# A change to a kernel

A Trainium2 kernel in Tile. Each change is traced through the code before it is run; then its result is given, and at the end why.

## The inputs

The reference program's inputs, by name, type and shape:

~~~text
x: float32 [4, 512, 256]
ctx_1024: float32 [4, 512, 256]
g_xattn: float32 [2]
g_ffn: float32 [2]
L0_xattn_wq: float32 [256, 256]
L0_xattn_bq: float32 [256]
L0_xattn_wk: float32 [256, 256]
L0_xattn_bk: float32 [256]
L0_xattn_wv: float32 [256, 256]
L0_xattn_bv: float32 [256]
L0_xattn_wo: float32 [256, 256]
L0_xattn_bo: float32 [256]
L0_xattn_pos_bias: float32 [512, 512]
L0_xattn_gamma: float32 [256]
L0_xattn_beta: float32 [256]
L0_xattn_w1: float32 [256, 1024]
L0_xattn_b1: float32 [1024]
L0_xattn_w2: float32 [1024, 256]
L0_xattn_b2: float32 [256]
L0_ffn_w_router: float32 [8, 256]
L0_ffn_w1_stack: float32 [8, 256, 256]
L0_ffn_w2_stack: float32 [8, 256, 256]
L0_ffn_ws1: float32 [512, 256]
L0_ffn_ws2: float32 [256, 512]
L1_xattn_Wq: float32 [256, 256]
L1_xattn_Wk: float32 [256, 256]
L1_xattn_Wv: float32 [256, 256]
L1_xattn_gru_wih: float32 [768, 256]
L1_xattn_gru_whh: float32 [768, 256]
L1_xattn_gru_bih: float32 [768]
L1_xattn_gru_bhh: float32 [768]
L1_xattn_slot_norm_w: float32 [256]
L1_xattn_input_norm_w: float32 [256]
L1_ffn_router_w: float32 [8, 256]
L1_ffn_gate_w: float32 [8, 256, 512]
L1_ffn_gate_b: float32 [8, 512]
L1_ffn_up_w: float32 [8, 256, 512]
L1_ffn_up_b: float32 [8, 512]
L1_ffn_down_w: float32 [8, 512, 256]
L1_ffn_down_b: float32 [8, 256]
~~~

## The kernel

This version passes the check below. Parts that the changes do not touch are left out, as marked.

~~~python
from contextlib import ExitStack
import concourse.bass as bass
import concourse.tile as tile
from concourse import mybir
from concourse.masks import make_identity
from concourse._compat import with_exitstack
FP = mybir.dt.float32
AF = mybir.ActivationFunctionType
ALU = mybir.AluOpType
AX = mybir.AxisListType
P = 128
B, T, D = 4, 512, 256
NT = T // P
ND = D // P
H = 1024
NH = H // P
E = 8
FS = 512
FF = 512
NFF = FF // P
WIN = 64
ITERS = 3
N = B * T
BLK = 256
KB = BLK // P
CAP = N
# ... lines 27 to 33 stand in the diff
FAR = 4 * N
AWAY = 4 * ROWS
I32 = mybir.dt.int32
ROW_VECS = ["bv", "bo", "gamma", "beta", "b2"]
ROW_W = len(ROW_VECS) * D + 4
COL_VECS = {
    "bq": 2, "bk": 2, "b1": NH, "snw": 2, "inw": 2, "bih": 6, "bhh": 6,
    "gate_b": E * NFF, "up_b": E * NFF,
}
COL_AT = {}
_at = 0
for _k, _n in COL_VECS.items():
    COL_AT[_k] = _at
    _at += _n
COL_W = _at
@with_exitstack
def flamingo_kernel(
    ctx: ExitStack, tc: tile.TileContext,
    x, cx, rows, cols, wqkvo, pos_bias, w1, w2,
    router0, w1_stack, w2_stack, ws1, ws2,
    wqkv1, wih, whh,
    router1, gate_w, up_w, down_w, down_b, out,
):
    nc = tc.nc
    PSUM = bass.MemoryType.PSUM
    const = ctx.enter_context(tc.tile_pool(name="const", bufs=1))
    wst = ctx.enter_context(tc.tile_pool(name="wst", bufs=5))
    small = ctx.enter_context(tc.tile_pool(name="small", bufs=4))
    ps_mm = ctx.enter_context(tc.tile_pool(name="ps_mm", bufs=4, space=PSUM))
    ps_tr = ctx.enter_context(tc.tile_pool(name="ps_tr", bufs=2, space=PSUM))
    ps_tok = ctx.enter_context(tc.tile_pool(name="ps_tok", bufs=2, space=PSUM))
    def mm_tile():
        return ps_mm.tile([P, T], FP, tag="mm", name="mm")
    def tr_tile():
        return ps_tr.tile([P, T], FP, tag="tr", name="tr")
    def tok_tile():
        return ps_tok.tile([P, 2, D], FP, tag="tok", name="tok")
    def chunked(w):
        return w.rearrange("(n p) f -> p n f", p=P)
    def load_w(name, *parts):
        n = sum(w.shape[0] // P for w in parts)
        f = parts[0].shape[1]
        t = wst.tile([P, n, f], FP, tag="w", name=name)
        at = 0
        for w in parts:
            k = w.shape[0] // P
            nc.sync.dma_start(out=t[:, at : at + k, :], in_=chunked(w))
            at += k
        return t
    xs, cs = [], []
    for b in range(B):
        xt = const.tile([P, NT, D], FP, tag=f"x{b}", name=f"x{b}")
        ct = const.tile([P, NT, D], FP, tag=f"c{b}", name=f"c{b}")
        xs.append(xt)
        cs.append(ct)
    def load_tokens(b):
        nc.sync.dma_start(out=xs[b], in_=chunked(x[b]))
        nc.sync.dma_start(out=cs[b], in_=chunked(cx[b]))
    half = NT // 2
    for g in range(2):
        part = slice(g * half, (g + 1) * half)
        nc.sync.dma_start(out=xs[0][:, part, :], in_=chunked(x[0])[:, part, :])
    nc.sync.dma_start(out=cs[0], in_=chunked(cx[0]))
    wqkvo_t = wst.tile([P, 4 * ND, D], FP, tag="w", name="wqkvo_t")
    for g in range(2):
        part = slice(g * 2 * ND, (g + 1) * 2 * ND)
        nc.sync.dma_start(out=wqkvo_t[:, part, :], in_=chunked(wqkvo)[:, part, :])
    col_t = const.tile([P, COL_W], FP, tag="cols", name="col_t")
    nc.scalar.dma_start(out=col_t, in_=cols)
    gcol = const.tile([P, 2, ND], FP, tag="gcol", name="gcol")
    row_t = const.tile([P, ROW_W], FP, tag="rows", name="row_t")
    ident = const.tile([P, P], FP, tag="ident", name="ident")
    make_identity(nc, ident)
    ones = const.tile([P, P], FP, tag="ones", name="ones")
    nc.gpsimd.memset(ones, 1.0)
# ... lines 109 to 123 left out
    def row_b(name, n=NT):
        return row(name).unsqueeze(1).to_broadcast([P, n, D])
# ... lines 126 to 149 left out
    full = iota("full", [[0, E], [BLK, E]], [P, E, E])
    slot = iota("slot", [[1, NBLK], [0, E]], [P, NBLK, E])
# ... lines 152 to 157 left out
    dram = ctx.enter_context(tc.tile_pool(name="dram", bufs=1, space=bass.MemoryType.DRAM))
    zero = const.tile([P, W1], FP, tag="zero", name="zero")
    nc.gpsimd.memset(zero, 0.0)
    sorted_x = dram.tile([ROWS, D], FP, tag="sorted_x", name="sorted_x")
    sorted_x1 = dram.tile([ROWS, W1], FP, tag="sorted_x1", name="sorted_x1")
    sorted_y = dram.tile([NBLK * BLK, D], FP, tag="sorted_y", name="sorted_y")
# ... lines 164 to 171 left out
    def clear(rows, width):
        for at, n in [(h, 1024) for h in range(0, E * CAP, 1024)] + [(E * CAP, BLK)]:
            nc.sync.dma_start(
                out=rows[at : at + n, :].rearrange("(p k) d -> p k d", p=P),
                in_=zero[:, :width].unsqueeze(1).to_broadcast([P, n // P, width]),
# ... lines 177 to 220 left out
    class Experts:
        def __init__(self, name, rows, rw, norm_eps, gate):
            self.name, self.rw, self.norm_eps, self.gate = name, rw, norm_eps, gate
            self.xs, self.ys = rows, sorted_y
# ... lines 225 to 236 left out
        def choose(self, lp):
# ... lines 238 to 243 left out
            def bc(a):
                return a.unsqueeze(2).to_broadcast(shape)
            def pick(hot, src, mx, tag):
                cand = s8(tag + "c")
                nc.vector.tensor_tensor(cand, src, bc(mx), ALU.is_equal)
                nc.vector.tensor_tensor(
                    cand, cand, rev.unsqueeze(1).to_broadcast(shape), ALU.mult
# ... lines 251 to 267 left out
            both = small.tile([P, NT + 1, E], FP, tag="both", name="both", bufs=2)
# ... lines 269 to 290 left out
            self.w.append(w)
            self.hots.append(hots)
            self.picked.append(both)
        def count(self):
# ... lines 295 to 297 left out
            for i in range(1, NT + 1):
                nc.tensor.matmul(
                    pp[:, i * E :], ones, flat[:, : (NT + 1 - i) * E],
# ... lines 301 to 303 left out
        def locate(self, pp):
            b = len(self.row)
            rows_at = small.tile([P, NT + 1, E], FP, tag="rows_at", name="rows_at", bufs=2)
            nc.vector.tensor_tensor(
                rows_at, pp.rearrange("p (a b) -> p a b", b=E),
                self.base.unsqueeze(1).to_broadcast([P, NT + 1, E]), ALU.add,
# ... lines 310 to 320 left out
            at = small.tile([P, 2 * NT], I32, tag="at", name="at", bufs=2)
            nc.vector.tensor_copy(at, row)
            self.row.append(row)
            return at
        def scatter(self, xn, at, tiles, last=False):
            for i in tiles:
                for k in range(2):
# ... lines 328 to 333 left out
                    tc.declare_no_dep(
                        ins.ins, group=self.name, reason="rows of other tokens"
                    )
                    tc.add_to_no_dep_group(self.name, ins.ins)
                    if last:
                        tc.declare_no_dep(ins.ins, group="early", reason="rows of full blocks")
# ... lines 340 to 347 left out
        def compare(self, n, op, name):
            more = small.tile([P, E, E], FP, tag="s88", name="more")
            nc.vector.tensor_tensor(more, n.unsqueeze(2).to_broadcast([P, E, E]), full, op)
            return self.sum8(more, name)
        def begun(self):
            return self.compare(self.rows_taken(), ALU.is_gt, "count")
        def upto(self, count):
            before = small.tile([P, E, E], FP, tag="s88", name="before")
            nc.vector.tensor_tensor(
                before, count.unsqueeze(1).to_broadcast([P, E, E]), upto, ALU.mult
            )
            return self.sum8(before, "ends")
        def plan(self, name, slots, ends, step, first=None):
            past = small.tile([P, NBLK, E], FP, tag="past", name="past", bufs=1)
            past = past[:, :slots, :]
            nc.vector.tensor_tensor(
                past, slot[:, :slots, :], ends.unsqueeze(1).to_broadcast([P, slots, E]), ALU.is_ge
# ... lines 365 to 367 left out
            nc.vector.tensor_tensor(
                past, past, step.unsqueeze(1).to_broadcast([P, slots, E]), ALU.mult
            )
            start = small.tile([P, NBLK], FP, tag="start", name="start", bufs=1)
# ... lines 372 to 374 left out
            if first is not None:
                nc.vector.tensor_scalar(start, start, first, None, ALU.add)
            nc.vector.tensor_scalar(start, start, float(BLK), None, ALU.mult)
            nc.vector.scalar_tensor_tensor(start, who, float(CAP), start, ALU.mult, ALU.add)
            tab = const.tile([P, 3, slots], I32, tag=f"tab{name}", name=f"tab{name}")
            nc.vector.tensor_copy(tab[:, 2, :], who)
            nc.vector.tensor_scalar(tab[:, 0, :], who, float(E - 1), None, ALU.min)
            nc.vector.tensor_scalar(tab[:, 1, :], start, float(ROWS - BLK), None, ALU.min)
            return tab, who
        def blocks(self):
            count = self.begun()
            ends = self.upto(count)
            self.tab, _ = self.plan(self.name, NBLK, ends, count)
            self.shift = shift = const.tile([P, E], FP, tag="shift", name="shift")
            nc.vector.tensor_tensor(shift, ends, count, ALU.subtract)
            nc.vector.scalar_tensor_tensor(
                shift, shift, float(BLK), region, ALU.mult, ALU.subtract
            )
        def place(self, b):
            shape = [P, 2 * NT, E]
            by = small.tile(shape, FP, tag="by", name="by", bufs=2)
            nc.vector.tensor_tensor(
                by, self.hots[b].rearrange("p k a b -> p (k a) b"),
                self.shift.unsqueeze(1).to_broadcast(shape), ALU.mult,
            )
            off = small.tile([P, 2 * NT], FP, tag="off", name="off", bufs=2)
            nc.vector.tensor_reduce(off, by, AX.X, ALU.add)
            back = const.tile([P, 2 * NT], I32, tag=f"back{b}", name=f"back{b}")
            nc.vector.tensor_tensor(back, off, self.row[b], ALU.add)
            self.back.append(back)
        def early(self):
            n = self.rows_taken()
            nc.vector.tensor_scalar(n, n, float(BLK), None, ALU.subtract)
            fulls = self.compare(n, ALU.is_ge, "count")
            ends = self.upto(fulls)
            taken = const.tile([P, E], FP, tag="taken", name="taken")
            nc.vector.tensor_tensor(taken, fulls, ends, ALU.subtract)
            nc.vector.tensor_scalar(taken, taken, float(EARLY), 0.0, ALU.add, ALU.max)
            nc.vector.tensor_tensor(taken, taken, fulls, ALU.min)
            self.taken = taken
            self.done = const.tile([P, E], FP, tag="done", name="done")
            nc.vector.scalar_tensor_tensor(
                self.done, taken, float(BLK), region, ALU.mult, ALU.add
            )
            return self.plan("early", EARLY, self.upto(taken), taken)
        def late(self):
            count = self.begun()
            left = small.tile([P, E], FP, tag="left", name="left")
            nc.vector.tensor_tensor(left, count, self.taken, ALU.subtract)
            step = small.tile([P, E], FP, tag="step", name="step")
            nc.vector.tensor_copy(step, count)
            nc.vector.tensor_tensor(
                step[:, : E - 1], step[:, : E - 1], self.taken[:, 1:], ALU.subtract
            )
            return self.plan(
                "late", NBLK - EARLY, self.upto(left), step, first=self.taken[:, 0:1]
            )
        def label_rows(self, xr, b):
            row = self.row[b]
            nc.vector.tensor_copy(xr[:, :, AT_2 + 1], row[:, :NT])
            nc.vector.tensor_tensor(
                xr[:, :, AT_DIFF + 1], row[:, NT:], row[:, :NT], ALU.subtract
            )
        def label(self, xr, b):
            hots, w = self.hots[b], self.w[b]
            nc.vector.tensor_copy(xr[:, :, AT_2], w[:, 1, :])
            nc.vector.tensor_tensor(xr[:, :, AT_DIFF], w[:, 0, :], w[:, 1, :], ALU.subtract)
            nc.vector.tensor_scalar(xr[:, :, AT_TOKEN], token, float(b * T), None, ALU.add)
            which = small.tile([P, 2, NT, E], FP, tag="which", name="which", bufs=2)
            for k in range(2):
                nc.vector.tensor_tensor(
                    which[:, k], hots[:, k], number.unsqueeze(1).to_broadcast([P, NT, E]),
                    ALU.mult,
                )
            nc.vector.tensor_reduce(xr[:, :, AT_2 + 2], which[:, 0], AX.X, ALU.add)
            second = small.tile([P, NT], FP, tag="second", name="second", bufs=2)
            nc.vector.tensor_reduce(second, which[:, 1], AX.X, ALU.add)
            nc.vector.tensor_tensor(
                xr[:, :, AT_DIFF + 2], second, xr[:, :, AT_2 + 2], ALU.subtract
            )
        def block(self, s, tab=None):
            tab = self.tab if tab is None else tab
            sp = [mybir.EngineType.SP]
            why = "a sum of eight zeros and ones, bounded by min"
            e = nc.values_load(
                tab[0:1, 0, s : s + 1], engines=sp, min_val=0, max_val=E - 1,
                skip_runtime_bounds_check_because=why,
            )
            at = nc.values_load(
                tab[0:1, 1, s : s + 1], engines=sp, min_val=0, max_val=ROWS - BLK,
# ... lines 465 to 470 stand in the diff
            return nc.sync.dma_start(out=xb, in_=self.rows(self.xs, at))
        def turn(self, pool, xb, evac=evac):
            tp = tr_tile()
            for c in range(ND):
                for k in range(KB):
                    at_c = c * BLK + k * P
                    nc.tensor.transpose(
                        tp[:, at_c : at_c + P], xb[:, k, c * P : (c + 1) * P], ident
                    )
            xT = pool.tile([P, ND, BLK], FP, tag="xT", name="xT")
            evac(xT.rearrange("p c t -> p (c t)"), tp)
            return xT
        def store(self, pool, s, op, evac=evac):
            yb = pool.tile([P, KB, D], FP, tag="yb", name="yb")
            evac(yb, op)
            nc.sync.dma_start(out=self.rows(self.ys, s * BLK), in_=yb)
        def gather(self, got, b, tiles):
            for n, i in enumerate(tiles):
                for k in range(2):
                    q = k * NT + i
                    nc.gpsimd.indirect_dma_start(
                        out=got[:, 2 * n + k, :], out_offset=None, in_=self.ys[:, :],
                        in_offset=bass.IndirectOffsetOnAxis(
                            ap=self.back[b][:, q : q + 1], axis=0
                        ),
                    )
        def combine(self, got, b, i, n):
            acc = xs[b][:, i, :]
            for k in range(2):
                nc.vector.scalar_tensor_tensor(
                    acc, got[:, 2 * n + k, :], self.w[b][:, k, i : i + 1], acc,
                    ALU.mult, ALU.add,
                )
    moe0 = Experts("moe0", sorted_x, rw0, 0.0, tg[:, 2:3])
    moe1 = Experts("moe1", sorted_x1, rw1, 1e-9, tg[:, 3:4])
    in_order = {
        mybir.EngineType.PE, mybir.EngineType.DVE, mybir.EngineType.Activation,
        mybir.EngineType.SP,
    }
    bp1 = ctx.enter_context(tc.tile_pool(name="b1", bufs=1))
    bp2 = ctx.enter_context(tc.tile_pool(name="b2", bufs=2))
    st_a = ExitStack()
    ap = st_a.enter_context(tc.tile_pool(name="a1", bufs=1))
    ap2 = st_a.enter_context(tc.tile_pool(name="a2", bufs=2))
    st_o = ExitStack()
    st_o.enter_context(tc.manual_schedule(engines=in_order))
    pw = ap.tile([P, NT, T], FP, tag="h1T", name="pw", bufs=2)
    for i in range(NT):
        js = slice(max(i - 1, 0) * P, min(i + 2, NT) * P)
        nc.sync.dma_start(out=pw[:, i, js], in_=chunked(pos_bias)[:, i, js])
    nc.sync.dma_start(out=row_t, in_=rows.partition_broadcast(P))
    load_tokens(1)
    for k, v in enumerate(("gamma", "beta")):
        i = ROW_VECS.index(v) * D
        nc.sync.dma_start(out=gcol[:, k, :], in_=rows[i : i + D].rearrange("(c p) -> p c", p=P))
    w1_t = load_w("w1_t", w1)
    w2_t = load_w("w2_t", w2)
    load_tokens(2)
    ws = wst.tile([P, 2 * ND, FS], FP, tag="w", name="ws")
    ws_t = ws[:, :ND, :]
    ws2_t = ws[:, ND:, :].rearrange("p n (m d) -> p (n m) d", d=D)
    nc.sync.dma_start(out=ws_t, in_=chunked(ws1))
    nc.sync.dma_start(out=ws2_t, in_=chunked(ws2))
    nc.sync.dma_start(out=rw0, in_=chunked(router0))
    load_tokens(3)
    nc.sync.dma_start(out=wqkv1_t, in_=chunked(wqkv1))
    nc.sync.dma_start(out=rw1, in_=chunked(router1))
    clear(sorted_x, D)
    act, dve, pool = nc.scalar.copy, nc.vector.tensor_copy, nc.gpsimd
    A = [{} for _ in range(B)]
    TILES = range(NT)
    EDGE = 2 * P
    def wq(c, o):
        return feat(wqkvo_t, c, o)
    def wk(c, o):
        return feat(wqkvo_t, ND + c, o)
    def wv(c):
        return wqkvo_t[:, 2 * ND + c, :]
    def wo(c):
        return wqkvo_t[:, 3 * ND + c, :]
    class Norm:
        def __init__(self, tag):
            self.st = small.tile([P, NT, 6], FP, tag=f"st{tag}", name="st", bufs=2)
            self.mv = small.tile([P, NT, 2], FP, tag=f"mv{tag}", name="mv", bufs=2)
            self.ve = small.tile([P, NT], FP, tag=f"ve{tag}", name="ve", bufs=2)
            self.rs = small.tile([P, NT], FP, tag=f"rs{tag}", name="rs", bufs=2)
        def stats(self, src, tiles=TILES):
            for i in tiles:
                nc.vector.bn_stats(self.st[:, i, :], src[:, i, :])
                nc.vector.bn_aggr(self.mv[:, i, :], self.st[:, i, :])
        def power(self, part=slice(0, NT)):
            nc.vector.tensor_scalar(
                self.ve[:, part], self.mv[:, part, 1], 1.0, 1e-5, ALU.mult, ALU.add
            )
            pool.tensor_tensor(self.rs[:, part], self.ve[:, part], mhalf[:, part], ALU.pow)
        def apply(self, dst, src, tiles=TILES):
            for i in tiles:
                nc.vector.tensor_scalar(
                    dst[:, i, :], src[:, i, :], self.mv[:, i, 0:1], self.rs[:, i : i + 1],
                    ALU.subtract, ALU.mult,
                )
    ew = [ap.tile([P, 3, EDGE + 2], FP, tag=f"ew{h}", name=f"ew{h}") for h in range(2)]
    base = ap.tile([P, T], FP, tag="base", name="base")
    nm = small.tile([P, NT], FP, tag="nm", name="nm")
    far = small.tile([P, NT], FP, tag="far", name="far")
    def near(i):
        return slice(max(i - 1, 0) * P, min(i + 2, NT) * P)
    def window_max():
        for i in TILES:
            js = near(i)
            at = js.start - (i - 1) * P
            pool.tensor_tensor(
                pw[:, i, js], pw[:, i, js], inside[:, at : at + js.stop - js.start], ALU.mult
            )
            nc.vector.tensor_reduce(nm[:, i : i + 1], pw[:, i, js], AX.X, ALU.max, negate=True)
    def window_exp():
        for i in TILES:
            nc.scalar.activation(
                pw[:, i, near(i)], pw[:, i, near(i)], AF.Exp, bias=nm[:, i : i + 1]
            )
        nc.scalar.activation(far, nm, AF.Exp)
    def window_turn():
        def turned(*pairs):
            tp = tr_tile()
            for k, (i, j) in enumerate(pairs):
                nc.tensor.transpose(
                    tp[:, k * P : (k + 1) * P], pw[:, i, j * P : (j + 1) * P], ident
                )
            return tp
        def both(tp):
            return tp.rearrange("p (j t) -> p j t", j=2)
        act(ew[0][:, 0:2, :EDGE], both(turned((0, 0), (1, 0), (0, 1), (1, 1))))
        dve(ew[1][:, 1:3, :EDGE], both(turned((2, 2), (3, 2), (2, 3), (3, 3))))
        tp = turned((1, 2), (2, 1))
        act(ew[0][:, 2, P:EDGE], tp[:, :P])
        act(ew[1][:, 0, :P], tp[:, P : 2 * P])
        tp = tr_tile()
        for i in TILES:
            nc.tensor.transpose(
                tp[:, i * P : (i + 1) * P], far[:, i : i + 1].to_broadcast([P, P]), ident
            )
        dve(base, tp)
    mixed = [const.tile([P, D], FP, tag=f"mix{k}", name="mixed") for k in range(3)]
    def mix_rows():
        nc.scalar.activation(tg, row_t[:, ROW_W - 4 :], AF.Tanh)
        pool.tensor_tensor(mixed[2], row("beta"), row("b2"), ALU.add)
        for k, v in enumerate(("gamma", "beta")):
            pool.tensor_scalar(mixed[k], row(v), tg[:, 0:1], None, ALU.mult)
    def spread(v):
        return v.unsqueeze(1).to_broadcast([P, NT, D])
    def in_stats(b, tiles=TILES):
# ... lines 622 to 627 left out
    def in_apply(b, tiles=TILES, eng=pool):
# ... lines 629 to 718 left out
    def attend(b, behind=()):
# ... lines 720 to 740 left out
        for fn, of in behind:
            fn(*of)
# ... lines 743 to 774 left out
    def ff_in(b, **between):
        a = A[b]
        a["h1T"] = []
        for fc in range(NH):
            if fc % 4 == 0:
                a["h1T"].append(ap.tile([P, NH // 2, T], FP, tag="h1T", name="h1T", bufs=2))
# ... lines 781 to 783 left out
            for fn, of in between.get(f"f{fc}", ()):
                fn(*of)
# ... lines 786 to 803 left out
    def out_apply(b, tiles=TILES):
# ... lines 805 to 824 left out
    def moe_turn(b):
# ... lines 826 to 828 left out
        a["lp"] = moe0.logits(a["xnT"])
    def moe_choose(b):
        moe0.choose(A[b]["lp"])
    def moe_count(b):
        A[b]["pp"] = moe0.count()
    def moe_locate(b):
        a = A[b]
        moe0.scatter(a["xn"], moe0.locate(a["pp"]), TILES)
# ... lines 837 to 840 left out
    def shared_in(b, **between):
        a = A[b]
        hs = a["hs"] = bp1.tile([P, FS // P, T], FP, tag="hs", name="hs")
        for f in range(FS // P):
# ... lines 845 to 847 left out
            for fn, of in between.get(f"f{f}", ()):
                fn(*of)
# ... lines 850 to 963 left out
    def product_turn():
        both = []
        for at in (0, ND):
# ... lines 967 to 975 left out
            both.append(w)
# ... lines 977 to 987 left out
            tp = tr_tile()
            for i in TILES:
                nc.tensor.transpose(
                    tp[:, i * P : (i + 1) * P], cs[b][:, i, c * P : (c + 1) * P], ident
                )
            if c == 0:
                nc.vector.tensor_scalar(pT[:, c, :], tp, col("inw", c), None, ALU.mult)
            else:
                nc.scalar.activation(pT[:, c, :], tp, AF.Copy, scale=col("inw", c))
        return pT
    def ctx_keys(b, pT):
        kT = kpool.tile([P, ND, T], FP, tag=f"kT{b}", name=f"kT{b}")
        for o in range(ND):
            kp = mm_tile()
            project(kp, [(feat(wkq, c, o), pT[:, c, :]) for c in range(ND)])
            if o == 0:
                nc.vector.tensor_scalar(kT[:, o, :], kp, col("snw", o), None, ALU.mult)
            else:
                nc.scalar.activation(kT[:, o, :], kp, AF.Copy, scale=col("snw", o))
        kTs.append(kT)
    def ctx_values(b, pT):
        for g in range(NT // 2):
            vp = tok_tile()
            for k in range(2):
                project(
                    vp[:, k, :],
                    [
                        (tokens(pT, c, 2 * g + k), wqkv1_t[:, 2 * ND + c, :])
                        for c in range(ND)
                    ],
                )
            (act, dve)[g](cs[b][:, 2 * g : 2 * g + 2, :], vp)
    moe_turn(3)
    moe_choose(3)
    shared_in(3)
    moe_count(3)
    moe_locate(3)
    nat = product_turn()
    shared_out(3, 0)
    moe0.blocks()
    shared_out(3, 1)
    wkq = product(*nat)
    p0 = ctx_turn(0)
    ctx_keys(0, p0)
    ctx_values(0, p0)
    class Block:
        def __init__(self, s):
            self.s = s
            e, self.at = moe0.block(s)
            self.w = wst.tile([P, 2 * ND, D], FP, tag="w", name="w0")
            for h, src in enumerate((w1_stack, w2_stack)):
                nc.sync.dma_start(
                    out=self.w[:, h * ND : (h + 1) * ND, :],
                    in_=chunked(src[bass.ds(e * D, D), :]),
                )
        def rows(self):
            self.xb = ep2.tile([P, KB, D], FP, tag="xb", name="xb")
            moe0.fetch(self.xb, self.at)
        def turn(self):
            self.xT = moe0.turn(ep2, self.xb, act)
        def up(self):
            he = self.he = ep2.tile([P, ND, BLK], FP, tag="he", name="he")
            hp = mm_tile().rearrange("p (f t) -> p f t", f=ND)
            for f in range(ND):
                project(
                    hp[:, f, :],
                    [(feat(self.w, c, f), self.xT[:, c, :]) for c in range(ND)],
                )
            relu2(bp2, he.rearrange("p f t -> p (f t)"), hp.rearrange("p f t -> p (f t)"))
        def down(self):
            op = tok_tile()
            for k in range(KB):
                project(
                    op[:, k, :],
                    [(tokens(self.he, f, k), self.w[:, ND + f, :]) for f in range(ND)],
# ... lines 1063 to 1081 stand in the diff
            ctx_norm(s // 4)
# ... lines 1083 to 1095 stand in the diff
        cp2 = st_c.enter_context(tc.tile_pool(name="c2", bufs=2))
        scale = float(D) ** -0.5
        hTs = []
        G = {}
        def c0g(b):
            if b:
                moe0.place(b)
            if b == 0:
                got = [bp1.tile([P, 2 * NT, D], FP, tag="hs", name="got")]
            else:
                pool, tag = (bp2, "xn") if b == 1 else (cp2, "xr")
                got = [pool.tile([P, NT, D], FP, tag=tag, name="got") for _ in range(2)]
            n = NT // len(got)
            for h, t in enumerate(got):
                moe0.gather(t, b, range(h * n, (h + 1) * n))
            G[b] = [(got[i // n], i % n) for i in range(NT)], Norm("0")
        def c0x(b, i):
            (got, n), norm = G[b][0][i], G[b][1]
            moe0.combine(got, b, i, n)
            norm.stats(xs[b], [i])
            if i == NT - 1:
                norm.power()
        def c0s(b):
            s0 = bp1.tile([P, NT, D], FP, tag="xnT", name="s0")
            G[b][1].apply(s0, xs[b])
            hT = cp.tile([P, ND, T], FP, tag=f"hT{b}", name=f"hT{b}")
            transpose_tokens(hT, s0)
            hTs.append(hT)
        C, S = {}, {}
        def c1a(b):
            c1a1(b)
            c1a2(b)
        def c1a1(b):
            hT = hTs[b]
            sq = const.tile([P, ND, T], FP, tag="rows", name="sq")
            nc.scalar.activation(sq, hT, AF.Square)
            nc.gpsimd.tensor_tensor(sq[:, 0, :], sq[:, 0, :], sq[:, 1, :], ALU.add)
            S[b] = sq
        def c1a2(b):
            sq = S[b]
            sp = tok_tile().rearrange("p a b -> p (a b)")[:, :NT]
            for i in range(NT):
                project(sp[:, i : i + 1], [(tokens(sq, 0, i), ones[:, 0:1])])
            rs = small.tile([P, NT], FP, tag="rs", name="rs")
            rsqrt4(rs, sp, 1.0 / D, 1e-6)
            S[b] = rs
        def c1b(b):
            hT, rs = hTs[b], S[b]
            bp = tr_tile()
            for i in range(NT):
                nc.tensor.transpose(
                    bp[:, i * P : (i + 1) * P], rs[:, i : i + 1].to_broadcast([P, P]), ident
                )
            sn = cp2.tile([P, ND, T], FP, tag="sn", name="sn")
            for c in range(ND):
                nc.vector.tensor_tensor(sn[:, c, :], hT[:, c, :], bp, ALU.mult)
            S[b] = sn
        def c1s(b):
            kT, v, sn = kTs[b], cs[b], S.pop(b)
            ex = cp2.tile([P, NT, T], FP, tag="ex", name="ex")
            vs = cp2.tile([P, NT, D + 1], FP, tag="vs", name="vs")
            def divide(j, se):
                nc.vector.reciprocal(vs[:, j, D : D + 1], se)
                nc.vector.tensor_scalar(
                    vs[:, j, 0:D], v[:, j, :], vs[:, j, D : D + 1], None, ALU.mult
                )
            sums = []
            for j in range(NT):
                scp = mm_tile()
                project(scp, [(tokens(kT, c, j), sn[:, c, :]) for c in range(ND)])
                nb = small.tile([P, 1], FP, tag="nb", name="nb")
                nc.vector.tensor_reduce(nb, scp, AX.X, ALU.max)
                nc.vector.tensor_scalar(nb, nb, -scale, None, ALU.mult)
                se = small.tile([P, 1], FP, tag="se", name="se")
                nc.scalar.activation(
                    ex[:, j, :], scp, AF.Exp, bias=nb, scale=scale, accum_out=se
                )
                sums.append(se)
# ... lines 1174 to 1179 left out
        def c1u1(b, behind=None):
            ex, vs = C[b]
            u = bp1.tile([P, NT, D], FP, tag="xnT", name="u")
            for i in range(NT):
                up = tok_tile().rearrange("p a b -> p (a b)")[:, : D + 1]
                project(up, [(tokens(ex, j, i), vs[:, j, :]) for j in range(NT)])
                rd = small.tile([P, 1], FP, tag="rd", name="rd")
                nc.vector.tensor_scalar(rd, up[:, D : D + 1], 1e-6, None, ALU.add)
                nc.vector.reciprocal(rd, rd)
                nc.scalar.activation(u[:, i, :], up[:, 0:D], AF.Copy, scale=rd)
# ... lines 1190 to 1196 left out
        def c2(b, mix=nc.gpsimd, **between):
            hT, uT = hTs[b], C.pop(b)
            xg = [(wih_t, c, uT[:, c, :]) for c in range(ND)]
            hg = [(whh_t, c, hT[:, c, :]) for c in range(ND)]
            rz = bp1.tile([P, 4, T], FP, tag="hs", name="rz")
            for g in range(4):
# ... lines 1203 to 1205 left out
                for fn, of in between.get(f"g{g}", ()):
                    fn(of)
# ... lines 1208 to 1213 left out
            for o in range(ND):
# ... lines 1215 to 1224 left out
                news.append(n)
                if o:
                    update(o - 1)
            for fn, of in between.get("end", ()):
                fn(of)
# ... lines 1230 to 1269 left out
        def d0b2(b):
            xr, xnT = R[b]
            R[b] = xr, moe1.logits(xnT)
        def d0b3(b):
            xr, lp = R[b]
            moe1.choose(lp)
            moe1.label(xr, b)
        def d0c1(b):
            R[b] = R[b][0], moe1.count()
        def d0c2(b):
            xr, pp = R[b]
            R[b] = xr, moe1.locate(pp)
            moe1.label_rows(xr, b)
        def d0c3(b, tiles=range(NT)):
            moe1.scatter(*R[b], tiles, b >= EARLY_B)
        class Job:
            def __init__(self, turn, s, plan, early):
                self.turn, self.s, self.early = turn, s, early
                self.tab, whos = plan
                self.who = whos[:, s : s + 1]
            def loads(self, rows_last=False):
                turn = self.turn
                e, self.at = moe1.block(self.s, self.tab)
                pool, tag = [(const, "x0"), (const, "x1"), (const, "x2"), (const, "rows")][turn % 4]
                self.xb = pool.tile([P, KB, W1], FP, tag=tag, name="xb")
                self.gu = wst.tile([P, 2 * ND, FF], FP, tag="w", name="gu")
                self.dn = const.tile([P, NFF, D], FP, tag=f"c{turn % 3}", name="dn")
                self.bias = cp2.tile([P, 2, NFF], FP, tag="bias", name="bias", bufs=3)
                self.db = const.tile([P, D], FP, tag=f"mix{turn % 3}", name="db")
                if not rows_last:
                    self.rows()
# ... lines 1301 to 1305 left out
                if rows_last:
                    self.rows()
# ... lines 1308 to 1313 left out
                nc.sync.dma_start(
                    out=self.db, in_=down_b[bass.ds(e, 1), :].to_broadcast([P, D])
                )
            def rows(self):
                ins = moe1.fetch(self.xb, self.at)
                if self.early:
                    tc.add_to_no_dep_group("early", ins.ins)
# ... lines 1321 to 1324 left out
            def turn_rows(self):
                self.xT = moe1.turn(cp2, self.xn, nc.scalar.copy)
            def choice1(self):
# ... lines 1328 to 1331 left out
                nc.vector.tensor_tensor(
                    val, xb[:, :, AT_DIFF : AT_DIFF + 3],
                    mine.unsqueeze(2).to_broadcast([P, KB, 3]), ALU.mult,
# ... lines 1335 to 1338 left out
                nc.vector.tensor_tensor(
                    hot, number.unsqueeze(1).to_broadcast([P, KB, E]),
                    val[:, :, 2:3].to_broadcast([P, KB, E]), ALU.is_equal,
                )
                nc.vector.tensor_tensor(
                    hot, hot, moe1.done.unsqueeze(1).to_broadcast([P, KB, E]), ALU.mult
# ... lines 1345 to 1362 left out
            def up(self, f):
                gu, bias = self.gu, self.bias
                if f == 0:
                    self.h = bp2.tile([P, NFF, BLK], FP, tag="xn", name="h")
                hp = mm_tile().rearrange("p (h t) -> p h t", h=2)
                for g in range(2):
                    project(
                        hp[:, g, :],
                        [(feat(gu, g * ND + c, f), self.xT[:, c, :]) for c in range(ND)],
                    )
                sl = bp2.tile([P, BLK], FP, tag="relu", name="sl")
                nc.scalar.activation(sl, hp[:, 0, :], AF.Silu, bias=bias[:, 0, f : f + 1])
                nc.vector.scalar_tensor_tensor(
                    self.h[:, f, :], hp[:, 1, :], bias[:, 1, f : f + 1], sl, ALU.add, ALU.mult
                )
# ... lines 1378 to 1389 left out
            def down(self, keep=True):
                both = cp2.tile([P, 2, KB, D], FP, tag="ex", name="y")
                self.y, self.z = both[:, 0], both[:, 1]
                for k in range(KB):
                    op = tok_tile()[:, 0, :]
                    project(op, [(tokens(self.h, f, k), self.dn[:, f, :]) for f in range(NFF)])
                    nc.vector.tensor_tensor(self.y[:, k, :], op, self.db, ALU.add)
                    if keep:
                        self.keep(k)
                    else:
                        self.finish(k)
            def keep(self, k):
# ... lines 1402 to 1405 left out
                if k == KB - 1:
                    nc.sync.dma_start(out=moe1.rows(results, self.at), in_=self.z)
            def finish(self, k):
# ... lines 1409 to 1418 left out
                tc.declare_no_dep(ins.ins, group="out", reason="rows of other tokens")
# ... lines 1420 to 1446 left out
        def first_loads(_):
            early = moe1.early()
            jobs.extend(Job(s, s, early, True) for s in range(EARLY))
# ... lines 1450 to 1459 left out
        d0a1(0)
        u = c1u1(2)
        d0a2(0)
        d0a3(0)
        c1u2(2, u)
        c1a1(3)
        c2(
            1, mix=nc.vector, g0=[(c1a2, 3), (d0b1, 0)], g1=[(d0b2, 0), (d0b3, 0)],
            g2=[(c1b, 3)], g3=[(d0c1, 0)],
        )
        d0c2(0)
        d0c3(0)
        c2(
            2, mix=nc.vector, g0=[(d0a1, 1), (d0a2, 1)], g1=[(d0a3, 1)], g2=[(d0b1, 1)],
            g3=[(d0b2, 1), (d0b3, 1)],
        )
        c1s(3)
        d0a1(2)
        u = c1u1(3)
        d0a2(2)
        d0c1(1)
        d0c2(1)
        d0a3(2)
        d0c3(1)
        c1u2(3, u)
        d0b1(2, act)
        d0b2(2)
        d0b3(2)
        c2(
            3, mix=nc.vector, g0=[(d0c1, 2), (d0c2, 2), (d0c3, 2)], g1=[(first_loads, 0)],
            end=[(first_norm, 0)],
        )
        jobs[0].choice1()
        jobs[0].choice2()
        last = B - 1
        late = []
        def plan_late():
            late.append(moe1.late())
            jobs.extend(Job(EARLY + s, s, late[0], False) for s in range(NBLK - EARLY))
        route = {
            (0, 4): [lambda: d0a1(last), lambda: d0a2(last)],
            (1, 1): [lambda: d0a3(last)],
            (1, 4): [lambda: d0b1(last, act)],
            (2, 0): [lambda: d0b2(last)],
            (2, 1): [lambda: d0b3(last)],
            (2, 3): [lambda: d0c1(last), lambda: d0c2(last), lambda: d0c3(last)],
            (3, 1): [plan_late],
        }
        def on_the_way(*at):
            for fn in route.get(at, ()):
                fn()
        def work(s, end, first=0):
            job = jobs[s]
            following = jobs[s + 1] if s + 1 < end else None
            if s + 2 < min(end, len(jobs)) and s + 2 != EARLY:
                jobs[s + 2].loads()
            for f in range(NFF):
                job.up(f)
                if f == 0:
                    if s > first:
                        for k in range(KB):
                            jobs[s - 1].finish(k)
                    job.gather()
                if following and f == 1:
                    following.norm()
                if following and f == 2:
                    following.choice1()
                if following and f == 3:
                    following.choice2()
                on_the_way(s, f)
                if s == EARLY - 2 and f == 3:
                    jobs[EARLY].loads(rows_last=True)
                    following = jobs[s + 1]
            if following:
# ... lines 1534 to 1547 stand in the diff
                jobs[s].loads()
            jobs[SURE].norm()
            jobs[SURE].choice1()
            jobs[SURE].choice2()
            jobs[SURE].turn_rows()
            for s in range(SURE, NBLK):
                work(s, NBLK, SURE)
    st_k.close()
def kernel(**inputs):
    import numpy as np
    import concourse.bacc as bacc
    from concourse.bass_utils import run_bass_kernel_spmd
    a = {k: np.asarray(v) for k, v in inputs.items()}
    x0 = {k[len("L0_xattn_") :]: v for k, v in a.items() if k.startswith("L0_xattn_")}
    x1 = {k[len("L1_xattn_") :]: v for k, v in a.items() if k.startswith("L1_xattn_")}
    def chunks(v):
        return v.reshape(-1, P).T
    col_src = {
        "bq": x0["bq"], "bk": x0["bk"], "b1": x0["b1"],
        "snw": x1["slot_norm_w"], "inw": x1["input_norm_w"],
        "bih": x1["gru_bih"], "bhh": x1["gru_bhh"],
        "gate_b": a["L1_ffn_gate_b"], "up_b": a["L1_ffn_up_b"],
    }
    arrays = {
        "x": a["x"],
        "cx": a["ctx_1024"],
        "rows": np.concatenate([x0[n] for n in ROW_VECS] + [a["g_xattn"], a["g_ffn"]]),
        "cols": np.concatenate([chunks(col_src[n]) for n in COL_VECS], axis=1),
        "wqkvo": np.concatenate([x0[n] for n in ("wq", "wk", "wv", "wo")], axis=0),
        "pos_bias": x0["pos_bias"],
        "w1": x0["w1"],
        "w2": x0["w2"],
        "router0": a["L0_ffn_w_router"].T,
        "w1_stack": a["L0_ffn_w1_stack"].transpose(0, 2, 1).reshape(E * D, D),
        "w2_stack": a["L0_ffn_w2_stack"].transpose(0, 2, 1).reshape(E * D, D),
        "ws1": a["L0_ffn_ws1"].T,
        "ws2": a["L0_ffn_ws2"].T,
        "wqkv1": np.concatenate([x1[n].T for n in ("Wq", "Wk", "Wv")], axis=0),
        "wih": x1["gru_wih"].T,
        "whh": x1["gru_whh"].T,
        "router1": a["L1_ffn_router_w"].T,
        "gate_w": a["L1_ffn_gate_w"],
        "up_w": a["L1_ffn_up_w"],
        "down_w": a["L1_ffn_down_w"],
        "down_b": a["L1_ffn_down_b"],
    }
    arrays = {f"in_{k}": np.ascontiguousarray(v) for k, v in arrays.items()}
    nc = bacc.Bacc("TRN2", target_bir_lowering=False, num_devices=1)
    args = [
        nc.dram_tensor(k, v.shape, mybir.dt.from_np(v.dtype), kind="ExternalInput").ap()
        for k, v in arrays.items()
    ]
    args.append(nc.dram_tensor("out", (B, T, D), FP, kind="ExternalOutput").ap())
    with tile.TileContext(nc) as tc:
        flamingo_kernel(tc, *args)
    r = run_bass_kernel_spmd(nc, [arrays], core_ids=[0])
    return r.results[0]["out"]
~~~

## The check

Each version is built for the chip and then run in the instruction-level simulator with its race detector on. The run must end, and the outputs must be finite and agree with the reference within bounds. A version can fail by a data race, a semaphore race, a deadlock, NaN or inf, wrong values, a read of memory that it has not written, or a refusal by the build. The simulator fills memory that was never written with NaN and refuses most reads of bytes that still belong to an earlier tile. Tile gives a tile its slot at its first write; tiles of one tag take their slots in the order in which the code first writes them, while other ready work may be reordered; a deadlock over slots is found when the kernel is built.

## Change 1, to the kernel above

~~~diff
--- before.py
+++ after.py
@@ -27,7 +27,7 @@
 NBLK = (2 * N - E) // BLK + E
 ROWS = E * CAP + BLK
 EARLY_B = B - 1
-SURE = NBLK - 2
+SURE0, SURE = NBLK - 4, NBLK - 2
 EARLY = -(-(2 * EARLY_B * T - E * (BLK - 1)) // BLK)
 AT_2, AT_DIFF, AT_TOKEN, AT_NORM = D, D + 3, D + 6, D + 7
 W1 = D + 9
@@ -465,6 +465,11 @@
                 skip_runtime_bounds_check_because="a region's start, bounded by min",
             )
             return e, at
+        def used(self, tab, s):
+            return nc.values_load(
+                tab[0:1, 2, s : s + 1], min_val=0, max_val=E,
+                skip_runtime_bounds_check_because="a sum of eight zeros and ones",
+            )
         def rows(self, t, at):
             return t[bass.ds(at, BLK), :].rearrange("(p k) d -> p k d", k=KB)
         def fetch(self, xb, at):
@@ -1063,19 +1068,27 @@
                 )
             moe0.store(ep2, self.s, op, dve)
     AHEAD = 3
-    blocks = [Block(s) for s in range(AHEAD)]
+    blocks = []
+    def load_block(s):
+        blocks.append(Block(s))
+        blocks[-1].rows()
+    def block(s, first, end):
+        if s + AHEAD < end:
+            load_block(s + AHEAD)
+        if s + 1 < end:
+            blocks[s + 1].turn()
+        blocks[s].up()
+        if s > first:
+            blocks[s - 1].down()
+    for s in range(AHEAD):
+        blocks.append(Block(s))
     for s in range(AHEAD):
         blocks[s].rows()
     blocks[0].turn()
-    for s in range(NBLK):
-        if s + AHEAD < NBLK:
-            blocks.append(Block(s + AHEAD))
-            blocks[-1].rows()
-        if s + 1 < NBLK:
-            blocks[s + 1].turn()
-        blocks[s].up()
-        if s:
-            blocks[s - 1].down()
+    for s in range(SURE0):
+        if s == SURE0 - 3:
+            more0 = moe0.used(moe0.tab, SURE0)
+        block(s, 0, SURE0)
         if s == 2:
             moe0.place(0)
         if s in (4, 8, 12):
@@ -1083,13 +1096,20 @@
         if s in (6, 10, 14):
             ctx_scale((s - 2) // 4)
     blocks[-1].down()
+    wih_t = load_w("wih_t", wih)
+    whh_t = load_w("whh_t", whh)
+    with tc.If(more0 < E + 1, preferred_fallthrough_block=False):
+        for s in range(SURE0, SURE0 + AHEAD):
+            load_block(s)
+        blocks[SURE0].turn()
+        for s in range(SURE0, NBLK):
+            block(s, SURE0, NBLK)
+        blocks[-1].down()
     for b in range(1, B):
         pT = ctx_turn(b)
         ctx_keys(b, pT)
         ctx_values(b, pT)
     st_b.close()
-    wih_t = load_w("wih_t", wih)
-    whh_t = load_w("whh_t", whh)
     clear(sorted_x1, W1)
     with ExitStack() as st_c:
         cp = st_c.enter_context(tc.tile_pool(name="c1", bufs=1))
@@ -1534,14 +1554,13 @@
                 following.turn_rows()
             job.down(keep=following is not None)
             on_the_way(s, NFF)
+        more = []
         jobs[0].turn_rows()
         for s in range(SURE):
+            if s == SURE - 2:
+                more.append(moe1.used(late[0][0], SURE - EARLY))
             work(s, SURE)
-        more = nc.values_load(
-            late[0][0][0:1, 2, SURE - EARLY : SURE - EARLY + 1], min_val=0, max_val=E,
-            skip_runtime_bounds_check_because="a sum of eight zeros and ones",
-        )
-        with tc.If(more < E):
+        with tc.If(more[0] < E + 1, preferred_fallthrough_block=False):
             for k in range(KB):
                 jobs[SURE - 1].keep(k)
             for s in (SURE, SURE + 1):
~~~

### Trace

1. Hunks, in order.
   - Constants: `SURE0, SURE = NBLK - 4, NBLK - 2`. With N = 2048, NBLK = 4088 // 256 + 8 = 23, so SURE0 = 19 and SURE = 21. EARLY is 5.
   - `used`: a `values_load` of row 2 of a plan table, with no `engines=`, so for all engines.
   - Layer-0 expert loop: split into slots 0..18 outside and 19..22 inside a new `tc.If`. It touches, among others, wst tag `w` (5 slots), ep2 tags `xb`, `xT`, `he`, `yb`, PSUM tags `tr`, `mm`, `tok`, and DRAM `sorted_y`.
   - `wih_t` and `whh_t` (tag `w`) move ahead of the If and of the remaining `ctx_*` calls.
   - Last loop: `more` is loaded at s == 19, and the If condition becomes `more[0] < E + 1`.

2. What do the conditions evaluate to? `tab[:, 2, :]` is a copy of `who`, a sum of eight zeros and ones, so at most E = 8. `more0 < E + 1` is 8 < 9 at worst. Both Ifs are taken on every input, and no slot is skipped. For layer 0 that is all 23 slots, the same set the old loop computed.

3. Are the table reads legal and early enough? `moe0.tab` is written by `moe0.blocks()`, called before the first Block. `used(moe0.tab, 19)` reads `tab[0:1, 2, 19:20]` of 23 columns. In the last loop, `late` is filled by `plan_late` at route (3, 1). The read at s == 19 takes `late[0][0]`, the table of the pair returned by `plan`, at index 21 - 5 = 16 of 18 columns. The dtype is I32, as for the other two rows. `more` is a list appended once, at s = 19, which is inside `range(21)`. Both names exist before use.

4. Slot indices of the first loop by hand.
   - Blocks 0, 1, 2 are built, then their rows are fetched, as before.
   - s = 0: 3 < 19, load 3; turn 1; up 0; no down.
   - s = 8: load 11, turn 9, up 8, down 7.
   - s = 15: load 18. s = 16: 19 < 19 is false; `more0` is loaded.
   - s = 18: no load, no turn, up 18, down 17. Then `blocks[-1].down()` is block 18.
   - The hooks at s = 2, 4, 8, 12, 6, 10, 14 all fall below 19, so every `ctx_norm` and `ctx_scale` call still happens.

5. Inside the If: `range(19, 22)` appends 19, 20, 21, so list positions match slot numbers. `blocks[19].turn()`. block(19): loads 22, turns 20, up 19, no down because s > first is false; block 18 is already down. block(20): turn 21, up 20, down 19. block(21): turn 22, up 21, down 20. block(22): up 22, down 21. Then `blocks[-1].down()` is 22. Each slot is stored once, at `s * BLK`, and the last store covers rows 5632 to 5887 of `sorted_y`, which has 23 * 256 = 5888 rows.

6. Could wst deadlock? Tag `w` has 5 slots and `wih_t` and `whh_t` now hold two through the If, since their first readers are in `c2`. That leaves three. In first-write order 19, 20, 21 take slots of older blocks that are all down by then. Block 22's weights must wait for `blocks[19].down()`, in block(20). On PE the work before it is turn 19, turn 20, up 19, turn 21, up 20. These need the weights of 19 and 20 and the rows of 19, 20 and 21, all issued on SP before load 22. PE therefore reaches down 19 without needing load 22, and the chain ends.

7. That closes only if no further `w` slot is held across the If. With two free slots, the SP queue would hold load 21 until down 19, the rows of 21 would follow it, and PE's turn 21 stands before down 19: a cycle. The candidates are `wqkv1_t` and `wkq`, read by the later `ctx_keys` and `ctx_values`. Their allocation lines are left out. The printed hint is that every printed wst tile is created next to its load (`load_w`, `wqkvo_t`, `ws`, `w0`, `gu`), while `wqkv1_t` is loaded like `rw0` and `rw1` into a tile made earlier. This remains an open risk, not a finding.

8. `xb`, three slots: rows of 19, 20 and 21 take slots of blocks turned before the If. Rows of 22 wait for turn 19, which comes after the three `load_block` calls but depends only on rows of 19, fetched earlier on SP. `yb`: the store of 19 precedes any reuse on SP. No cycle.

9. PSUM: `mm` 4, `tr` 2 and `tok` 2 slots are each a bank, 8 in all, unchanged. The operands inside the If are the same calls as before: transposes and matmuls into PSUM, evacuations on Activation and DVE. Nothing gives GpSimd a PSUM operand.

10. Ordering over the If's exit: stores of slots 19 to 22 into `sorted_y` are read by `moe0.gather` in `c0g`. They are DMAs, and the Trainium skill's DMA page says two DMAs through one engine are unordered unless the completion semaphore is waited on. The store is a plain `nc.sync.dma_start` of a tracked DRAM tile, and `declare_no_dep` is printed only for scatters and `ins` of other groups, none of them in `store`, so the dependency stays tracked and receives its wait.

11. Loads of `wih_t` and `whh_t` may still be in flight while the If runs. Their readers in `c2` carry tracked waits, and no tile in the If shares those slots.

12. Last If: always taken, so jobs 21 and 22 run even when unused. For an unused slot `who` is E. Row 0 is bounded to E - 1 and the start to ROWS - BLK = E * CAP, the 256 rows that `clear` zeroes. Slots below 21 could already be unused under the old code, so this path is handled in general. The masking lines of `choice2` and `finish` are left out. `jobs[20].keep(k)` reads `y` made outside and writes `z`, as in the old branch.

13. Space: no new tile, tag or pool. `preferred_fallthrough_block` is a builder argument, and the Trainium skill does not say anything of it.

14. Weighing: the indices, the tables and the stores all close. The riskiest new access is block 22's weight write in wst with `wih_t` and `whh_t` resident. It is closed by `blocks[s - 1].down()` in block(20), provided three slots are free. A deadlock is the leading alternative, through an unseen resident of tag `w`. The forecast is that the version passes.

Verdict before the run: it passes the check (chance of passing: 68 in 100).

### Result

The version deadlocked.

~~~text
DeadlockException: Deadlock detected!
Tile both_5744 (needed by I-5745, InstMemset from kernel.py::269) is waiting for a slot of tag 'both' (without tag= or offset=, a tile's tag is its name) of pool 'small' (bufs=2); all of that tag's slots are held by both_5261, both_5479.
Tile w0_2923 (needed by I-2916, BassTileConditionalBlock from kernel.py::1101) is waiting for a slot of tag 'w' of pool 'wst' (bufs=5); only 2 of that tag's slots are held (by whh_t_2914, wih_t_2912), but this control-flow block can't start until as many are free as its body uses.
If the tiles on a line above must be live at the same time, raise bufs= for their tag or give some of them another tag.
  line 1620, in kernel: with tile.TileContext(nc) as tc:
~~~

## Trying a fix

The second line of the message names the fault: the conditional block at line 1101 waits for slots of tag `w`, with two of five held, by `wih_t` and `whh_t`. As the message puts it, this block starts only when as many slots are free as its body uses. The body writes weights of slots 19, 20, 21, and `block(19)` loads 22 before `blocks[19].down()`: four live tiles, three free slots. Step 6 let 22 wait inside the body, but the wait comes before it. The holders' readers are in `c2`, after the `If`, so nothing frees them. The moved `load_w` lines set this off. The `both` line, from a later `choose`, is likely a consequence of work halted behind the block. A repair must leave four slots free; loading both matrices just after the body does so and keeps `AHEAD` and five buffers.

~~~diff
--- before.py
+++ after.py
@@ -1097,6 +1097,4 @@
             ctx_scale((s - 2) // 4)
     blocks[-1].down()
-    wih_t = load_w("wih_t", wih)
-    whh_t = load_w("whh_t", whh)
     with tc.If(more0 < E + 1, preferred_fallthrough_block=False):
         for s in range(SURE0, SURE0 + AHEAD):
@@ -1106,4 +1104,6 @@
             block(s, SURE0, NBLK)
         blocks[-1].down()
+    wih_t = load_w("wih_t", wih)
+    whh_t = load_w("whh_t", whh)
     for b in range(1, B):
         pT = ctx_turn(b)
~~~

The message lists only `whh_t` and `wih_t` as holders of tag `w`, so without them all five slots can be free before the `If`, against four weight tiles in its body. Afterwards the two loads take free slots of the tag, still ahead of the `ctx_*` calls. No space is added. The remaining risk is a second fault that the deadlock hid, in another tag of the body or in the last `If`; a pass is more likely. Chance of passing: 80 in 100.

The patched version passed the check.

The run confirms that the build no longer stops and that the outputs agree with the reference; the patched version was not run on a chip. The patch cures the fault. It gives up the loading of `wih_t` and `whh_t` ahead of the `If`, and keeps them ahead of the `ctx_*` calls. That the `both` line was a consequence is borne out, since it went without an edit of its own. The attempt said that a repair must leave four slots free, which is too strict: a body with only three weight tiles would also meet the count. That variant was not run.

## Why change 1 failed

The deciding rule comes from the message: a control-flow block can't start until as many slots of a tag are free as its body uses, so reuse inside the body cannot supply a slot that is missing at its entry because a tile read only after the block holds it.

Before the change these expert loads stood in straight-line code, where a load can wait for an older block's `down`, and `wih_t` and `whh_t` were loaded after the whole loop.

On a chip. The build stops while the instructions are being ordered, so no program exists and nothing reaches a chip.

The trace in hindsight. Step 6 went wrong. It counted correctly that `wih_t` and `whh_t` leave three slots, then let block 22 wait inside the body: "PE therefore reaches down 19 without needing load 22, and the chain ends." That reasoning fits straight-line code. It assumed without checking that a slot missing at the entry may be supplied by the running body. Counting `load_block` for 19, 20, 21 and 22 against three free slots would have shown the shortage.

Step 7 sought the danger in an unseen further resident of tag `w`; the message lists only two holders, so that suspicion was not the cause. Step 14's closure, "provided three slots are free", falls with step 6: three were free and the build still stopped. Step 14 did name a deadlock as the leading alternative, but through an unseen resident of the tag.

To carry over. When code moves into a `tc.If`, or loads move ahead of one, count for each tag the slots its body uses against those not held by tiles read only after the block; in this case all had to be free before the block could start, and reuse inside the body did not help.
